# A change to a kernel

A Trainium2 kernel in Tile for eight cores. Each change is traced through the code before it is run; then its result is given, and at the end why.

## The inputs

From the reference program:

~~~python
kernel_name = 'mk_seq_postln_d1_jaxref_r4_d93ed7'
~~~

The reference program's inputs, by name, type and shape, before any split over the cores:

~~~text
L0_attn_x: bfloat16 [2, 2048, 256]
L0_attn_w_dw: bfloat16 [256, 3]
L0_attn_w_pw: bfloat16 [256, 256]
L0_attn_w_qkv: bfloat16 [768, 256]
L0_attn_w_o: bfloat16 [256, 256]
L0_attn_w_gate: bfloat16 [256, 256]
L0_attn_b_gate: bfloat16 [256]
L0_attn_ln_g: bfloat16 [256]
L0_attn_ln_b: bfloat16 [256]
L0_attn_w_moe_gate: bfloat16 [4, 256]
L0_attn_w1: bfloat16 [4, 1024, 256]
L0_attn_b1: bfloat16 [4, 1024]
L0_attn_w2: bfloat16 [4, 256, 1024]
L0_attn_b2: bfloat16 [4, 256]
L0_ffn_W_router: bfloat16 [256, 8]
L0_ffn_b_router: bfloat16 [8]
L0_ffn_W1: bfloat16 [8, 256, 1024]
L0_ffn_b1: bfloat16 [8, 1024]
L0_ffn_W2: bfloat16 [8, 1024, 256]
L0_ffn_b2: bfloat16 [8, 256]
~~~

## The kernel

This version passes the check below. Parts that the changes do not touch are left out, as marked.

~~~python
import numpy as np
import ml_dtypes
import concourse.bass as bass
from concourse import mybir
from concourse.libnrt import PhysicalAddress, logical_to_physical_core_id
from concourse.kernels.custom_comms.operand import get_peer_info
BF = mybir.dt.bfloat16
F32 = mybir.dt.float32
I32 = mybir.dt.int32
U32 = mybir.dt.uint32
ACT = mybir.ActivationFunctionType
ALU = mybir.AluOpType
AX = mybir.AxisListType
ENGT = mybir.EngineType
NOSYNC = mybir.DependencyInfo(mybir.DependencyClass.NoSync, mybir.DependencyReason.DATA)
ALL8 = [list(range(8))]
NPBF = ml_dtypes.bfloat16
T = 512
NB = 4
D = 256
HB = 2
HT = 256
def input_shard_spec():
    return {
        "L0_attn_w1": (("core_a", "core_b"), "hbm", None),
        "L0_attn_w2": (("core_a", "core_b"), None, "hbm"),
    }
def _tables():
# ... lines 29 to 35 left out
    cs = np.zeros((4, 128, 2, T), np.float32)
# ... lines 37 to 44 left out
    ident = np.eye(128)
# ... lines 46 to 51 left out
    con1 = np.concatenate(
        [np.tile(causal, (1, 4)), np.tile((causal - 1) * 1e30, (1, 4)), bd, bd], axis=1
# ... lines 54 to 65 left out
    even = ((d // 16) % 2 == 0).astype(np.float32)
# ... lines 67 to 76 left out
def _peer(arm, q):
    ph = logical_to_physical_core_id(arm.logical - arm.logical % 8 + q, arm.node_id_4)
    return PhysicalAddress.from_phys(ph, node_id=arm.node_id_4)
def _engines(src, dst):
    return bin(get_peer_info(src, dst).peer_dma_mask).count("1")
def kernel(tc, ins, outs):
    from contextlib import ExitStack
    with ExitStack() as es:
        _body(tc, ins, outs, es)
def _body(tc, ins, outs, es):
    from contextlib import ExitStack
    nc = tc.nc
    V, S, G, PE = nc.vector, nc.scalar, nc.gpsimd, nc.tensor
# ... lines 90 to 99 left out
    def ct(shape, dt, name, tag=None):
        return cp.tile(shape, dt, name=name, tag=tag or name)
    def wt(shape, dt, name, tag=None, bufs=2):
        return wk.tile(shape, dt, name=name, tag=tag or name, bufs=bufs)
    def pmm(shape, dt=F32):
        return ps.tile(shape, dt, name="mm", tag="mm", bufs=3)
    turns = {"tr": 0, "acc": 0}
    def pone(name, i, shape, dt=F32):
        return ps.tile(shape, dt, name=name + str(i), tag=name + str(i), bufs=1)
    def ptr(shape, dt=BF):
        turns["tr"] ^= 1
        return pone("tr", turns["tr"], shape, dt)
    def pacc(shape, dt=F32):
        turns["acc"] ^= 1
        return pone("acc", turns["acc"], shape, dt)
    def pfa(shape, dt=F32):
        return ps.tile(shape, dt, name="fa", tag="fa", bufs=1)
    def behind(m, first):
        tc.add_manual_dep(m.ins, first.ins.name, NOSYNC, reason="first write of the bank")
# ... lines 119 to 122 left out
    x_tok = ct([128, NB, D], BF, "x_tok")
    nc.sync.dma_start(out=x_tok[:], in_=x[bass.ds(pid * T, T), :].rearrange("(b p) d -> p b d", p=128))
    wpn = ct([128, 2, D], BF, "wpn")
    nc.scalar.dma_start(out=wpn[:], in_=ins["L0_attn_w_pw"].rearrange("(b p) d -> p b d", p=128))
    wdw = ct([128, 2, 3], BF, "wdw")
    nc.gpsimd.dma_start(out=wdw[:], in_=ins["L0_attn_w_dw"].rearrange("(k p) j -> p k j", p=128))
    x_h = ct([3, D], BF, "x_h")
    nc.sync.dma_start(out=x_h[:], in_=x[bass.ds((pid * T + 4093) % 4096, 3), :])
    wqn = ct([128, 6, D], BF, "wqn", "wqn")
    nc.scalar.dma_start(out=wqn[:], in_=ins["L0_attn_w_qkv"].rearrange("(b p) d -> p b d", p=128))
    pc = ct([128, 12], F32, "pc")
    nc.sync.dma_start(out=pc[:], in_=pc_d[bass.ds(pid * 128, 128), :])
    w1s = ct([128, 4, D], BF, "w1s")
    nc.sync.dma_start(out=w1s[:], in_=ins["L0_attn_w1"].rearrange("a (b p) d -> p (a b) d", p=128))
    cs = ct([128, 2, T], BF, "cs")
    nc.sync.dma_start(out=cs[:].rearrange("p a t -> p (a t)"), in_=cs_d[bass.ds((pid % 4) * 128, 128), :])
    w2s = ct([128, 2, 512], BF, "w2s")
    nc.sync.dma_start(out=w2s[:], in_=ins["L0_attn_w2"].rearrange("a (k p) f -> p (a k) f", p=128))
    con1 = ct([128, 1296], BF, "con1")
    nc.sync.dma_start(out=con1[:], in_=con1_d[:, :])
    won = ct([128, 2, D], BF, "won")
    nc.sync.dma_start(out=won[:], in_=ins["L0_attn_w_o"].rearrange("(b p) d -> p b d", p=128))
    wgn = ct([128, 2, D], BF, "wgn")
    nc.sync.dma_start(out=wgn[:], in_=ins["L0_attn_w_gate"].rearrange("(b p) d -> p b d", p=128))
    bg = ct([128, D], BF, "bg")
    G.memset(bg[:], 0.0)
    nc.sync.dma_start(out=bg[0:1, :], in_=ins["L0_attn_b_gate"].rearrange("(a d) -> a d", a=1))
    vr = ct([128, 128], BF, "vr")
    G.memset(vr[:], 0.0)
    nc.sync.dma_start(out=vr[112:114, :], in_=ins["L0_attn_ln_g"].rearrange("(f p) -> f p", p=128))
    nc.sync.dma_start(out=vr[114:116, :], in_=ins["L0_attn_ln_b"].rearrange("(f p) -> f p", p=128))
    nc.sync.dma_start(out=vr[0:32, :], in_=ins["L0_attn_b1"].rearrange("e (f p) -> (e f) p", p=128))
    nc.sync.dma_start(out=vr[32:96, :], in_=ins["L0_ffn_b1"].rearrange("e (f p) -> (e f) p", p=128))
    nc.sync.dma_start(out=vr[116:124, :], in_=ins["L0_attn_w_moe_gate"].rearrange("e (f p) -> (e f) p", p=128))
    b2a = ct([128, D], BF, "b2a")
    G.memset(b2a[:], 0.0)
    nc.sync.dma_start(out=b2a[0:4, :], in_=ins["L0_attn_b2"][:, :])
    b2f = ct([128, D], BF, "b2f")
    G.memset(b2f[:], 0.0)
    nc.sync.dma_start(out=b2f[0:8, :], in_=ins["L0_ffn_b2"][:, :])
    con2 = ct([128, 928], BF, "con2")
    nc.sync.dma_start(out=con2[:], in_=con2_d[:, :])
    conf = ct([128, 136], F32, "conf")
    nc.sync.dma_start(out=conf[:], in_=conf_d[:, :])
    wr_b = ct([128, 2, 8], BF, "wr_b")
    nc.sync.dma_start(out=wr_b[:], in_=ins["L0_ffn_W_router"].rearrange("(k p) e -> p k e", p=128))
    br_b = ct([128, 8], BF, "br_b")
    nc.sync.dma_start(out=br_b[:], in_=ins["L0_ffn_b_router"].rearrange("(a d) -> a d", a=1).to_broadcast([128, 8]))
    ident = idt[:, 0:128]
    rot = idt[:, 128:256]
    cmask = con1[:, 0:512]
# ... lines 174 to 183 left out
    hm0, hm1 = pc[:, 0:1], pc[:, 1:2]
    even, odd = pc[:, 2:3], pc[:, 3:4]
    rmask = pc[:, 4:12]
    zbf = ct([128, 512], BF, "zbf")
# ... lines 188 to 194 left out
    wdf = ct([128, 2, 3], F32, "wdf")
    wpd = ct([128, 3, 2, D], BF, "wpd")
    wqT = ct([128, 2, 768], BF, "wqT", "wqT")
    wrT = ct([128, 2, 512], BF, "wrT")
    xT = ct([128, 2, 515], BF, "xT", "xT")
    x1T = ct([128, 2, 513], BF, "x1T")
    wsh = ct([128, 2, 1024], BF, "wsh")
    W8a = ct([128, 8, 1024], BF, "W8a")
    W8b = ct([128, 8, 1024], BF, "W8b")
    qT = ct([128, 2, T], BF, "qT", "qT")
    kT = ct([128, 2, T], BF, "kT")
    kTm = ct([128, 2, 2, T], BF, "kTm", "kTm")
    kt = ct([128, NB, D], BF, "kt", "kt")
    snd = ct([128, 34], F32, "snd")
    rcv = ct([128, 8, 34], F32, "rcv")
    woT = ct([128, 2, D], BF, "woT")
    wgT = ct([128, 2, D], BF, "wgT")
    vc = ct([128, 128], F32, "vc")
    wmg = ct([128, 2, 4], BF, "wmg")
    wr = ct([128, 2, 8], F32, "wr")
    br = ct([128, 8], F32, "br")
    wheel = [0]
    def bank(shape, dt=F32):
        wheel[0] += 1
        return (pmm, pmm, pmm, ptr, ptr, pfa)[wheel[0] % 6](shape, dt)
    def keep(n, w=None):
        w = w or pfa([128, 512])
        for _ in range(n):
            PE.matmul(w[:], zbf[:, 0:128], zbf[:], start=True, stop=True)
    warm = wt([128, 1], F32, "warm")
    S.activation(warm[:], nhalf[:, 0:1], ACT.Exp)
    keep(10)
    V.tensor_copy(wdf[:], wdw[:])
    pw = [ptr([128, 2, 128]) for _ in range(2)]
    for k in range(2):
        for b in range(2):
            PE.transpose(pw[k][:, b, :], wpn[:, b, k * 128 : k * 128 + 128], ident)
    px = [pmm([128, NB, 128], BF) for _ in range(2)]
    for k in range(2):
        for b in range(NB):
            PE.transpose(px[k][:, b, :], x_tok[:, b, k * 128 : k * 128 + 128], ident)
    ph = pmm([128, 2, 4], BF)
    for k in range(2):
        PE.transpose(ph[:, k, 0:3], x_h[0:3, k * 128 : k * 128 + 128], ident[0:3, 0:3])
    for j in range(3):
        V.tensor_scalar(wpd[:, j, 0, :], pw[0][:].rearrange("p b t -> p (b t)"), wdf[:, 0, j : j + 1], None, ALU.mult)
        S.activation(wpd[:, j, 1, :], pw[1][:].rearrange("p b t -> p (b t)"), ACT.Copy, scale=wdf[:, 1, j : j + 1])
    V.tensor_copy(xT[:, 0, 3:515], px[0][:].rearrange("p b t -> p (b t)"))
    S.copy(xT[:, 1, 3:515], px[1][:].rearrange("p b t -> p (b t)"))
    V.tensor_scalar(xT[:, :, 0:3], ph[:, :, 0:3], hm0, None, ALU.mult)
    def qkw(which, mat, tp):
        lo = which * 2
        for k in range(2):
            for b in range(2):
                PE.matmul(tp[:, k, b, :], wqn[:, lo + b, k * 128 : k * 128 + 128], mat, start=True, stop=True)
        return tp
    def qkw_e(which, dst, tp, eng):
        lo = which * 2
        eng(dst[:, :, lo * 128 : lo * 128 + 256], tp[:].rearrange("p k b t -> p k (b t)"))
    def sq(name, i):
        return pone(name, i, [128, 2, 2, 128])
    keep(3)
    k0 = qkw(1, ident, sq("acc", 0))
    k1 = qkw(1, rot, sq("acc", 1))
    qkw_e(1, wqT, k0, V.tensor_copy)
    qkw_e(1, wrT, k1, S.copy)
    v0 = qkw(2, ident, pfa([128, 2, 2, 128]))
    qkw_e(2, wqT, v0, V.tensor_copy)
    def share(i, tp):
        for h in range(2):
            for u in range(4):
                if i == 0:
                    src = w1s[:, u, h * 128 : h * 128 + 128]
                else:
                    fb, k = divmod(h * 4 + u, 2)
                    src = w2s[:, k, fb * 128 : fb * 128 + 128]
                PE.transpose(tp[h][:, u * 128 : u * 128 + 128], src, ident)
    def share_send(i):
        dst = (W8a, W8b)[i]
        with tc.collective(replica_groups=ALL8, shared_outs=[dst[:]], sems=1) as cc:
            inc = cc.remote_dma_broadcast_einops(dst[:], wsh[:, i, :], remote_sem=cc.sems[0], repeat="R p f -> S p R f")
            cc.wait_inc(cc.sems[0], inc, acquire=[dst[:]])
    def conv(c0, n, m):
        p_ = pmm([128, 257])
        for k in range(2):
            for j in range(3):
                PE.matmul(p_[:, 0:n], wpd[:, j, k, m * 128 : m * 128 + 128], xT[:, k, c0 + j : c0 + j + n], start=(k == 0 and j == 0), stop=False)
        PE.matmul(p_[:, 0:n], ident, xT[:, m, c0 + 2 : c0 + 2 + n], start=False, stop=True)
        (S.copy if m == 0 else V.tensor_copy)(x1T[:, m, c0 : c0 + n], p_[:, 0:n])
    conv(0, 257, 0)
    q0 = qkw(0, ident, sq("tr", 0))
    q1 = qkw(0, rot, sq("tr", 1))
    qkw_e(0, wqT, q0, V.tensor_copy)
    qkw_e(0, wrT, q1, S.copy)
    conv(0, 257, 1)
    s0 = [pone("acc", h, [128, 512], BF) for h in range(2)]
    share(0, s0)
    V.tensor_copy(wsh[:, 0, 0:512], s0[0][:])
    S.copy(wsh[:, 0, 512:1024], s0[1][:])
    share_send(0)
    conv(257, 256, 0)
    conv(257, 256, 1)
    def proj(which, c, mat, p_):
        off = which * 256 + c * 128
        for k in range(2):
            PE.matmul(p_[:], mat[:, k, off : off + 128], x1T[:, k, 1:513], start=(k == 0), stop=(k == 1))
        return p_
    def rope_t0(R, c):
        R["t0", c] = wt([128, T], BF, "rp0", None, 4)
        V.tensor_tensor(R["t0", c][:], R["p", c, 0][:], cs[:, 0, :], ALU.mult)
    def rope_p1(R, c):
        R["p1", c] = wt([128, T], BF, "rp1", None, 3)
        S.copy(R["p1", c][:], R["p", c, 1][:])
    def rope_z(R, c):
        t1 = wt([128, T], BF, "rpt")
        V.tensor_tensor(t1[:], R["p1", c][:], cs[:, 1, :], ALU.mult)
        z = wt([128, T], BF, "rpz")
        V.tensor_tensor(z[:], R["t0", c][:], t1[:], ALU.add)
        zm = wt([128, T], BF, "rpm")
        V.tensor_scalar(zm[:], z[:], 0.0, None, ALU.min)
        R["r", c] = wt([128, T], BF, "rpp")
        S.activation(R["r", c][:], z[:], ACT.Relu)
        R["e", c] = wt([128, T], BF, "rpe")
        S.activation(R["e", c][:], zm[:], ACT.Exp)
    def rope_phi(R, c, dst):
        V.tensor_tensor(dst[:, c, :], R["r", c][:], R["e", c][:], ALU.add)
    K_, Q_ = {}, {}
    K_["p", 0, 1] = proj(1, 0, wrT, pmm([128, T]))
    K_["p", 0, 0] = proj(1, 0, wqT, pmm([128, T]))
    K_["p", 1, 1] = proj(1, 1, wrT, pmm([128, T]))
    K_["p", 1, 0] = proj(1, 1, wqT, pone("acc", 1, [128, T]))
    pv = []
    for h in range(2):
        p_ = pone("tr", h, [128, 2, D])
        for i in range(2):
            b = h * 2 + i
            for k in range(2):
                PE.matmul(p_[:, i, :], x1T[:, k, 1 + b * 128 : 129 + b * 128], wqT[:, k, 512:768], start=(k == 0), stop=(k == 1))
        pv.append(p_)
    rope_p1(K_, 0)
    rope_t0(K_, 0)
    rope_p1(K_, 1)
    Q_["p", 0, 1] = proj(0, 0, wrT, pmm([128, T]))
    Q_["p", 0, 0] = proj(0, 0, wqT, pmm([128, T]))
    Q_["p", 1, 1] = proj(0, 1, wrT, pmm([128, T]))
    Q_["p", 1, 0] = proj(0, 1, wqT, pone("acc", 0, [128, T]))
    rope_z(K_, 0)
    rope_t0(K_, 1)
    rope_z(K_, 1)
    rope_phi(K_, 0, kT)
    for c in range(2):
        S.copy(va[:, c * 2 : c * 2 + 2, :, 0:16], pv[c][:].rearrange("p b (h m) -> p b h m", m=16))
    rope_t0(Q_, 0)
    rope_p1(Q_, 0)
    rope_phi(K_, 1, kT)
    s1 = [pfa([128, 512], BF), pone("acc", 1, [128, 512], BF)]
    share(1, s1)
    h1c = wt([128, 2], F32, "h1c")
    V.tensor_scalar(h1c[:], x1T[:, :, 0], hm0, None, ALU.mult)
    V.scalar_tensor_tensor(x1T[:, :, 0], x1T[:, :, 1], hm1, h1c[:], ALU.mult, ALU.add)
    rope_p1(Q_, 1)
    dT = ct([128, 2, T], BF, "dT", "w1s")
    tk = [pone("tr", h, [128, 2, 2, 128], BF) for h in range(2)]
    for h in range(2):
        for i in range(2):
            for c in range(2):
                PE.transpose(tk[h][:, i, c, :], kT[:, c, (h * 2 + i) * 128 : (h * 2 + i) * 128 + 128], ident)
    V.tensor_copy(kt[:, 0:2].rearrange("p b d -> p (b d)"), tk[0][:].rearrange("p b c t -> p (b c t)"))
    S.copy(kt[:, 2:4].rearrange("p b d -> p (b d)"), tk[1][:].rearrange("p b c t -> p (b c t)"))
    for c in range(2):
        G.tensor_scalar(kTm[:, 1, c, :], kT[:, c, :], odd, None, ALU.mult)
    G.tensor_tensor(dT[:], x1T[:, :, 1:513], x1T[:, :, 0:512], ALU.subtract)
    def state(n, p_):
        for c in range(2):
            for b in range(n):
                PE.matmul(p_[:, c, :], kt[:, b, c * 128 : c * 128 + 128], va[:, b, c * 8 : c * 8 + 8, :].rearrange("p h m -> p (h m)"), start=(b == 0), stop=(b == n - 1))
        return p_
    p_ = state(NB, pone("tr", 0, [128, 2, 136]))
    rope_z(Q_, 0)
    stm = wt([128, 272], F32, "stm", bufs=1)
    V.tensor_tensor(stm[:], p_[:].rearrange("p c f -> p (c f)"), bd2, ALU.mult)
    rope_t0(Q_, 1)
    V.tensor_reduce(snd[:].rearrange("p (c m) -> p c m", c=2), stm[:].rearrange("p (c h m) -> p c m h", c=2, m=17), AX.X, ALU.add)
    with tc.collective(replica_groups=ALL8, shared_outs=[rcv[:]], sems=1) as cc:
        inc = cc.remote_dma_broadcast_einops(rcv[:], snd[:], remote_sem=cc.sems[0], repeat="R p f -> S p R f")
        cc.wait_inc(cc.sems[0], inc, acquire=[rcv[:]])
    sl = ct([128, 3, 272], BF, "sl", "wqn")
    def prefix(j, p_):
        state(j + 1, p_)
        V.tensor_tensor(sl[:, j, :], p_[:].rearrange("p c f -> p (c f)"), bd2, ALU.mult)
    rope_z(Q_, 1)
    for c in range(2):
        S.activation(kTm[:, 0, c, :], kT[:, c, :], ACT.Copy, scale=even)
    rope_phi(Q_, 0, qT)
    S.copy(wsh[:, 1, 0:512], s1[0][:])
    S.copy(wsh[:, 1, 512:1024], s1[1][:])
    share_send(1)
    wT = [pone("tr", 1, [128, 2, 2, 128], BF), pone("acc", 1, [128, 2, 2, 128], BF)]
    for src, tp in ((wgn, wT[0]), (won, wT[1])):
        for k in range(2):
            for b in range(2):
                PE.transpose(tp[:, k, b, :], src[:, b, k * 128 : k * 128 + 128], ident)
    rope_phi(Q_, 1, qT)
    prefix(0, pone("tr", 0, [128, 2, 136]))
    for tp, dst, sc in ((wT[0], wgT, 1.0), (wT[1], woT, 0.5)):
        S.activation(dst[:].rearrange("p k e -> p (k e)"), tp[:].rearrange("p k b t -> p (k b t)"), ACT.Copy, scale=sc)
    keep(6)
    gate = ct([128, NB, D], BF, "gate", "w2s")
    def gates_(h):
        p_ = pfa([128, 2, D])
        for i in range(2):
            b = h * 2 + i
            for k in range(2):
                PE.matmul(p_[:, i, :], dT[:, k, b * 128 : b * 128 + 128], wgT[:, k, :], start=(k == 0), stop=False)
            PE.matmul(p_[:, i, :], ones_r0, bg[:], start=False, stop=True)
        S.activation(gate[:, h * 2 : h * 2 + 2, :].rearrange("p b d -> p (b d)"), p_[:].rearrange("p b d -> p (b d)"), ACT.Tanh, scale=0.5)
    x2 = ct([128, NB, D], F32, "x2")
    tp = pone("tr", 1, [128, 128], BF)
    PE.transpose(tp[:], vr[:], ident)
    S.copy(vc[:], tp[:])
    S.copy(wmg[:], tp[:, 116:124].rearrange("p (e k) -> p k e", k=2))
    G.tensor_copy(wr[:], wr_b[:])
    G.tensor_copy(br[:], br_b[:])
    hT = ct([128, 2, T], BF, "hT", "xT")
    gw = ct([128, NB, 4], F32, "gw")
    acc = ct([128, NB, D], F32, "acc")
    gwp = ct([128, NB, 128], BF, "gwp")
    G.memset(gwp[:].rearrange("p b e -> p (b e)"), 0.0)
    def rstd(mv, n):
        rs = wt([128, n], F32, "brs%d" % n)
        V.tensor_scalar(rs[:], mv, 1e-5, None, ALU.add)
        G.tensor_tensor(rs[:], rs[:], nhalf[:, 0:n], ALU.pow)
        return rs
    def stats(mv, src):
        st = wt([128, 6], F32, "bst")
        V.bn_stats(st[:], src)
        V.bn_aggr(mv, st[:])
    A = {}
    def hold(n):
        for _ in range(n):
            yield
    def blk(b):
        return slice(b * 128, b * 128 + 128)
    def scores(b, groups, bank, soft):
        bs = blk(b)
        if ("sT", b) not in A:
            A["sT", b] = wt([128, 4, 512], BF, "sT", "st4", 4)
        sT = A["sT", b]
        P_ = {i: bank([128, 4, 128], F32) for i in groups}
        for i in groups:
            if i in soft:
                PE.matmul(P_[i][:].rearrange("p a t -> p (a t)"), ident, negm, start=True, stop=False, skip_group_check=True)
        for i in groups:
            for c in range(2):
                for j in range(2):
                    PE.matmul(P_[i][:, c * 2 + j, :], kTm[32 * i : 32 * i + 32, j, c, bs], qT[32 * i : 32 * i + 32, c, bs], start=i not in soft, stop=True, skip_group_check=True)
        for i in groups:
            p_ = P_[i][:].rearrange("p a t -> p (a t)")
            if i in soft:
                S.activation(sT[:, i, :], p_, ACT.Relu)
            else:
                V.tensor_tensor(sT[:, i, :], p_, cmask, ALU.mult)
    sp = ct([128, 272], BF, "sp")
    def before():
        rw = wt([128, 8, 34], F32, "stm", bufs=1)
        V.tensor_tensor(rw[:], rcv[:], rmask.unsqueeze(2).to_broadcast([128, 8, 34]), ALU.mult)
        pre = wt([128, 34], F32, "pre")
        V.tensor_reduce(pre[:], rw[:].rearrange("p r m -> p m r"), AX.X, ALU.add)
        for c in range(2):
            V.tensor_tensor(
                sp[:, c * 136 : c * 136 + 136].rearrange("p (h m) -> p h m", m=17),
                bd2[:, 0:136].rearrange("p (h m) -> p h m", m=17),
                pre[:, c * 17 : c * 17 + 17].unsqueeze(1).to_broadcast([128, 8, 17]),
                ALU.mult,
            )
    w1f = ct([128, 16, 1024], BF, "w1f")
    w2f = ct([128, 64, D], BF, "w2f")
    G.tensor_copy(w1f[0:1, :, 0], W8b[0:1, 7, 0:16])
    G.tensor_copy(w2f[0:1, 0:64:8, 0], W8b[0:1, 6, 0:8])
    for e in range(8):
        nc.sync.dma_start(out=w1f[:, e * 2 : e * 2 + 2, :], in_=ins["L0_ffn_W1"][e].rearrange("(k p) f -> p k f", p=128))
        nc.sync.dma_start(out=w2f[:, e * 8 : e * 8 + 8, :], in_=ins["L0_ffn_W2"][e].rearrange("(b p) d -> p b d", p=128))
    def values(b, bank):
        bs = blk(b)
        sT = A["sT", b]
        av = bank([128, 272], F32)
        first = PE.matmul(av[:], ident, zbf[:, 0:272], start=True, stop=False, skip_group_check=True)
        if b > 0:
            for c in range(2):
                PE.matmul(av[:, c * 136 : c * 136 + 136], qT[:, c, bs], sl[:, b - 1, c * 136 : c * 136 + 136], start=False, stop=False, skip_group_check=True)
        for i in range(4):
            for c in range(2):
                for j in range(2):
                    h = c * 8 + i * 2 + j
                    PE.matmul(av[:, h * 17 : h * 17 + 17], sT[:, i, (c * 2 + j) * 128 : (c * 2 + j) * 128 + 128], va[:, b, h, :], start=False, stop=False, skip_group_check=True)
        for c in range(2):
            PE.matmul(av[:, c * 136 : c * 136 + 136], qT[:, c, bs], sp[:, c * 136 : c * 136 + 136], start=False, stop=(c == 1), skip_group_check=True)
        A["av", b] = av
    def divide(b):
        avv = A["av", b][:].rearrange("p (h m) -> p h m", m=17)
        rd = wt([128, 16], F32, "rd")
        V.tensor_scalar(rd[:], avv[:, :, 16], 1e-6, None, ALU.add)
        V.reciprocal(rd[:], rd[:])
        at = wt([128, 16, 16], BF, "at")
        V.tensor_tensor(at[:], avv[:, :, 0:16], rd[:].unsqueeze(2).to_broadcast([128, 16, 16]), ALU.mult)
        A["at", b] = at
    def turn_at(b):
        at = A["at", b]
        tp = ptr([128, 2, 128])
        for k in range(2):
            PE.transpose(tp[:, k, :], at[:].rearrange("p h m -> p (h m)")[:, k * 128 : k * 128 + 128], ident)
        A["ap", b] = tp
    def turned_at(b, copy):
        aT = wt([128, 2, 128], BF, "aT")
        copy(aT[:], A["ap", b][:])
        A["aT", b] = aT
    def project(b, bank):
        aT = A["aT", b]
        po = bank([128, 2, D], F32)
        for k in range(2):
            PE.matmul(po[:, 1, k * 128 : k * 128 + 128], x1T[:, k, 1 + b * 128 : 129 + b * 128], ident, start=True, stop=True, skip_group_check=True)
        for k in range(2):
            PE.matmul(po[:, 0, :], aT[:, k, :], woT[:, k, :], start=(k == 0), stop=(k == 1), skip_group_check=True)
        A["po", b] = po
    def residual(hf, part):
        b0 = hf * HB
        if part == 0:
            A["go"] = [wt([128, D], F32, "go", "rpz") for _ in range(2)]
            A["mv", hf] = wt([128, 2, 2], F32, "bmv")
            A["st"] = [wt([128, 6], F32, "bst") for _ in range(2)]
        for i in range(2):
            b = b0 + i
            po, go, st = A["po", b], A["go"][i], A["st"][i]
            if part == 0:
                V.scalar_tensor_tensor(go[:], gate[:, b, :], 1.0, po[:, 0, :], ALU.add, ALU.mult)
            elif part == 1:
                V.tensor_tensor(x2[:, b, :], go[:], po[:, 1, :], ALU.add)
            elif part == 2:
                V.bn_stats(st[:], x2[:, b, :])
            else:
                V.bn_aggr(A["mv", hf][:, i, :], st[:])
    def scale(hf):
        mv = A["mv", hf]
        rs = rstd(mv[:, :, 1], 2)
        nb = wt([128, 2], F32, "nb")
        V.scalar_tensor_tensor(nb[:], mv[:, :, 0], -1.0, rs[:], ALU.mult, ALU.mult)
        A["rs", hf], A["nb", hf] = rs, nb
    def hidden(b, eng):
        hf, i = divmod(b, 2)
        rs, nb = A["rs", hf], A["nb", hf]
        xh = wt([128, D], BF, "xh")
        if eng is S:
            S.activation(xh[:], x2[:, b, :], ACT.Identity, bias=nb[:, i : i + 1], scale=rs[:, i : i + 1])
        else:
            V.tensor_scalar(xh[:], x2[:, b, :], rs[:, i : i + 1], nb[:, i : i + 1], ALU.mult, ALU.add)
        A["xh", b] = xh
    def hidden_t(b):
        xh = A["xh", b]
        tp = ptr([128, 2, 128])
        for k in range(2):
            PE.transpose(tp[:, k, :], xh[:, k * 128 : k * 128 + 128], ident)
        A["xp", b] = tp
    def hidden_e(b, eng):
        bs, tp = blk(b), A["xp", b]
        for k in range(2):
            if eng is S:
                S.activation(hT[:, k, bs], tp[:, k, :], ACT.Identity, bias=vc[:, 114 + k : 115 + k], scale=vc[:, 112 + k : 113 + k])
            else:
                V.tensor_scalar(hT[:, k, bs], tp[:, k, :], vc[:, 112 + k : 113 + k], vc[:, 114 + k : 115 + k], ALU.mult, ALU.add)
    def gating(hf):
        b0 = hf * HB
        bb = slice(b0, b0 + 2)
        lp = pfa([128, 2, 4], F32)
        for i in range(2):
            for k in range(2):
                PE.matmul(lp[:, i, :], hT[:, k, (b0 + i) * 128 : (b0 + i) * 128 + 128], wmg[:, k, :], start=(k == 0), stop=(k == 1))
        yield
        mx = wt([128, 2], F32, "mx")
        V.tensor_reduce(mx[:], lp[:], AX.X, ALU.max)
        lg = wt([128, 2, 4], F32, "lg")
        V.tensor_tensor(lg[:], lp[:], mx[:].unsqueeze(2).to_broadcast([128, 2, 4]), ALU.subtract)
        yield from hold(3)
        th = wt([128, 2, 4], F32, "th")
        S.activation(th[:], lg[:], ACT.Tanh, scale=0.5)
        yield from hold(2)
        de = wt([128, 2, 4], F32, "de")
        V.tensor_scalar(de[:], th[:], -1.0, 1.0, ALU.mult, ALU.add)
        V.reciprocal(de[:], de[:])
        ex = wt([128, 2, 4], F32, "ex")
        V.scalar_tensor_tensor(ex[:], th[:], 1.0, de[:], ALU.add, ALU.mult)
        yield
        sm = wt([128, 2], F32, "sm")
        V.tensor_reduce(sm[:], ex[:], AX.X, ALU.add)
        V.reciprocal(sm[:], sm[:])
        V.tensor_tensor(gw[:, bb, :], ex[:], sm[:].unsqueeze(2).to_broadcast([128, 2, 4]), ALU.mult)
        V.tensor_copy(gwp[:, bb, 0:4], gw[:, bb, :])
        yield from hold(8)
        tp = pfa([128, 2, 128], BF)
        for i in range(2):
            PE.transpose(tp[:, i, :], gwp[:, b0 + i, :], ident)
        yield
        gT = wt([128, 2, 128], BF, "gT")
        V.tensor_copy(gT[:], tp[:])
        yield from hold(4)
        p_ = pfa([128, 2, D])
        for i in range(2):
            PE.matmul(p_[:, i, :], gT[:, i, :], b2a[:], start=True, stop=False)
            PE.matmul(p_[:, i, :], ident, x_tok[:, b0 + i, :], start=False, stop=True)
        yield
        for i in range(2):
            V.tensor_tensor(acc[:, b0 + i, :], p_[:, i, :], x2[:, b0 + i, :], ALU.add)
            yield
    def tail():
        prefix(2, ptr([128, 2, 136], F32))
        yield
        scores(3, (0, 1), ptr, ())
        yield from hold(7)
        scores(3, (2, 3), ptr, ())
        yield from hold(7)
        values(2, ptr)
        yield
        yield
        divide(2)
        values(3, ptr)
        turn_at(2)
        yield
# ... lines 621 to 626 left out
        yield
        project(2, ptr)
        yield from hold(2)
        project(3, ptr)
        yield
        for part in range(4):
            residual(1, part)
            yield from hold(2)
        scale(1)
        yield from hold(10)
        hidden(2, V)
# ... lines 638 to 647 left out
    H = {}
    def moe_up(m, c):
        hf, e = divmod(m, 4)
        t0 = hf * HT
        if c == 0:
            H[m] = wt([128, 8, HT], BF, "hid", "st4", 4)
        hid = H[m]
        p_ = pmm([128, 2, HT])
        for u in range(2):
            fb = c * 2 + u
            R, fi = 2 * e + fb // 4, fb % 4
            for k in range(2):
                PE.matmul(p_[:, u, :], W8a[:, R, k * 512 + fi * 128 : k * 512 + fi * 128 + 128], hT[:, k, t0 : t0 + HT], start=(k == 0), stop=(k == 1))
        for u in range(2):
            fb = c * 2 + u
            S.activation(hid[:, fb, :], p_[:, u, :], ACT.Silu, bias=vc[:, e * 8 + fb : e * 8 + fb + 1])
    def moe_down(m, c):
        hf, e = divmod(m, 4)
        if c == 0:
            H["y", m] = pacc([128, 2, D])
        hid, y = H[m], H["y", m]
        i = c // 2
        b = hf * HB + i
        for fb in range(c % 2 * 4, c % 2 * 4 + 4):
            R, fi = 2 * e + fb // 4, fb % 4
            PE.matmul(y[:, i, :], hid[:, fb, i * 128 : i * 128 + 128], W8b[:, R, fi * 256 : fi * 256 + 256], start=(fb == 0), stop=(fb == 7))
        if c == 3 and m < 7:
            for i in range(2):
                moe_acc(m, i)
    def moe_acc(m, i):
        hf, e = divmod(m, 4)
        b = hf * HB + i
        V.scalar_tensor_tensor(acc[:, b, :], H["y", m][:, i, :], gw[:, b, e : e + 1], acc[:, b, :], ALU.mult, ALU.add)
    x3 = ct([128, NB, D], F32, "x3", "kTm")
    x3b = ct([128, NB, D], BF, "x3b", "qT")
    wgt = ct([128, NB, 8], F32, "wgt")
    mine = ct([128, NB, D], BF, "mine", "kt")
    ENG = {"P": (PE, ENGT.PE), "A": (S, ENGT.Activation), "V": (V, ENGT.DVE)}
    yTs = ct([128, 3, 2, HT], BF, "yTs", "wqT")
    G.memset(yTs[:].rearrange("p i a b -> p (i a b)"), 0.0)
    TW = ct([128, 2, 2, 8, 2], BF, "TW")
    for hf in range(2):
        G.tensor_copy(TW[:, hf], tokc)
    regs = {}
    for key, (eng, _) in ENG.items():
        one = eng.alloc_register("one" + key)
        eng.reg_mov(one, 1)
        two = eng.alloc_register("two" + key)
        eng.reg_mov(two, 2)
        st = eng.alloc_register("st" + key)
        eng.reg_mov(st, 256 if key == "A" else 128)
        regs[key] = (one, two, st)
    def normed(hf, dst, lag):
        b0 = hf * HB
        mv = wt([128, 2, 2], F32, "bmv2")
        for i in range(2):
            stats(mv[:, i, :], acc[:, b0 + i, :])
            yield
        rs = rstd(mv[:, :, 1], 2)
        yield from hold(3 + 4 * lag)
        for i in range(2):
            V.tensor_scalar(dst[:, b0 + i, :], acc[:, b0 + i, :], mv[:, i, 0:1], rs[:, i : i + 1], ALU.subtract, ALU.mult)
            yield
    def route(hf, q, bank):
# ... lines 712 to 727 left out
        yield from hold(1 + 2 * lag)
        x3Tf = wt([128, 2, 2, 128], F32, "x3Tf", "rpt")
        S.copy(x3Tf[:].rearrange("p a b c -> p (a b c)"), tpf[:].rearrange("p a b c -> p (a b c)"))
        yield from hold(2 + 2 * lag)
        lp = bank([128, 2, 8], F32)
# ... lines 733 to 738 left out
        lo = wt([128, 2, 8], F32, "lo")
        V.tensor_tensor(lo[:], lp[:], br[:].unsqueeze(1).to_broadcast([128, 2, 8]), ALU.add)
        for i in range(2):
            V.max(m8[:, i, :], lo[:, i, :])
# ... lines 743 to 750 left out
        tt = wt([128, 2], F32, "tt")
        S.activation(tt[:], df[:], ACT.Tanh, scale=0.5)
        yield from hold(1 + 2 * lag)
        ww = wt([128, 2, 2], F32, "ww")
        V.tensor_scalar(ww[:, :, 1], tt[:], 0.5, 0.5, ALU.mult, ALU.add)
        V.tensor_scalar(ww[:, :, 0], tt[:], -0.5, 0.5, ALU.mult, ALU.add)
        yield
        wa = wt([128, 2, 2, 8], F32, "wa")
        for j in range(2):
            for i in range(2):
                V.tensor_scalar(wa[:, j, i, :], iota8, i8f[:, i, j : j + 1], ww[:, i, j : j + 1], ALU.is_equal, ALU.mult)
            yield
        V.tensor_tensor(wgt[:, b0 : b0 + 2, :], wa[:, 0], wa[:, 1], ALU.add)
        M = wt([128, 2, 8], BF, "M")
        V.tensor_scalar(M[:], wgt[:, b0 : b0 + 2, :], 0.0, None, ALU.is_gt)
# ... lines 766 to 777 left out
        ov = wt([1, 8], F32, "ov")
        V.tensor_scalar(ov[:], cr[0:1, 2, :], 128.0, 127.0, ALU.is_gt, ALU.mult)
        V.tensor_scalar(cnt[:, 8:16], ov[:], 1.0, None, ALU.add)
        r1 = wt([128, 2, 8], F32, "r1")
        V.scalar_tensor_tensor(r1[:], cr[:, 0:2, :], 1.0, M[:], ALU.add, ALU.mult)
        q["r1"] = r1
        wtp = bank([128, 2, 128], BF)
# ... lines 785 to 803 left out
    def onehot(i, half=None):
        q, e = Q[i // 8], i % 8
        if half != 1:
            q["P", e] = wt([128, 2, HT], BF, "P", "rp0", 4)
        P = q["P", e]
        for tb in (0, 1) if half is None else (half,):
            V.tensor_scalar(P[:, tb, :], iota1, q["r1"][:, tb, e : e + 1], None, ALU.is_equal)
    def gather_x(i):
        q, e = Q[i // 8], i % 8
        n1 = q["sh"]["P"][e][0]
        b0, P = q["hf"] * HB, q["P", e]
        xp = pone("tr", 0, [128, 2, HT])
        for k in range(2):
            for tb in range(2):
                PE.matmul(xp[:, k, :].shape_from_register(n1), x3b[:, b0 + tb, k * 128 : k * 128 + 128], P[:, tb, :].shape_from_register(n1), start=(tb == 0), stop=(tb == 1))
        xe = wt([128, 2, HT], BF, "xe", "rp1", 3)
        n2 = q["sh"]["A"][e][1]
        S.activation(xe[:].shape_from_register(n2), xp[:].shape_from_register(n2), ACT.Copy)
        q["xe", e] = xe
    def gather_t(i):
        q, e = Q[i // 8], i % 8
        P = q["P", e]
        twp = pone("tr" if i == 0 else "acc", 1, [128, 2, 2])
        for sb in range(2):
            for tb in range(2):
                PE.matmul(twp[:, sb, :], P[:, tb, sb * 128 : sb * 128 + 128], TW[:, q["hf"], tb, e, :], start=(tb == 0), stop=(tb == 1))
        q["tw", e] = twp
    def slots(i):
        q, e = Q[i // 8], i % 8
        tw = wt([128, 2, 2], F32, "tw", None, 3)
        S.copy(tw[:], q["tw", e][:])
        q["tw", e] = tw
    def scatter(i):
        q, e = Q[i // 8], i % 8
        tw = q["tw", e]
        PT = wt([128, HT], BF, "PT", None, 4)
        V.tensor_scalar(PT[:], iota1, tw[:, 0, 0:1], tw[:, 0, 1:2], ALU.is_equal, ALU.mult)
        PT2 = wt([128, HT], BF, "PT2", None, 4)
        G.tensor_scalar(PT2[:], iota1, tw[:, 1, 0:1], tw[:, 1, 1:2], ALU.is_equal, ALU.mult)
        q["PT", e] = (PT, PT2)
    def up(i, c):
# ... lines 845 to 853 left out
        for u in range(2):
            fb = c * 2 + u
            for k in range(2):
                PE.matmul(p_[:, u, :].shape_from_register(n1["P"]), w1f[:, e * 2 + k, fb * 128 : fb * 128 + 128], xe[:, k, :].shape_from_register(n1["P"]), start=(k == 0), stop=(k == 1))
        for u in range(2):
            fb = c * 2 + u
# ... lines 860 to 862 left out
            else:
                V.tensor_scalar(hid[:, fb, :].shape_from_register(n1["V"]), p_[:, u, :].shape_from_register(n1["V"]), bias, 0.0, ALU.add, ALU.max)
    def down(i, c):
        q, e = Q[i // 8], i % 8
        sh = q["sh"]
        hid = q["hid", e]
        n1 = {k: sh[k][e][0] for k in sh}
        yT = yTs[:, e % 3]
        if c == 0:
            q["yp", e] = pone("acc", 0, [128, 2, HT])
        yp = q["yp", e]
        k = c // 2
        for fb in range(c % 2 * 4, c % 2 * 4 + 4):
            PE.matmul(yp[:, k, :].shape_from_register(n1["P"]), w2f[:, e * 8 + fb, k * 128 : k * 128 + 128], hid[:, fb, :].shape_from_register(n1["P"]), start=(fb == 0), stop=(fb == 7))
        if c == 3:
            n2 = sh["A"][e][1]
            S.activation(yT.shape_from_register(n2), yp[:].shape_from_register(n2), ACT.Copy)
    def turn(i):
        q, e = Q[i // 8], i % 8
        n2 = q["sh"]["P"][e][1]
        yT = yTs[:, e % 3]
        ys = pone("tr", 1, [128, 2, 2, 128])
        for k in range(2):
            PE.matmul(ys[:, 0, k, :], yT[:, k, 0:128], ident, start=True, stop=True)
        for k in range(2):
            PE.matmul(ys[:, 1].shape_from_register(n2), yT[:, k, 128:256], id0[:, 128 - 128 * k : 384 - 128 * k].rearrange("p (a s) -> p a s", a=2).shape_from_register(n2), start=(k == 0), stop=(k == 1))
        q["ys", e] = ys
    def turned(i):
        q, e = Q[i // 8], i % 8
        n2 = q["sh"]["V"][e][1]
        ys = q["ys", e]
        yb = wt([128, 2, 2, 128], BF, "yb", "rpm", 2)
        S.copy(yb[:, 0], ys[:, 0])
        V.tensor_copy(yb[:, 1].shape_from_register(n2), ys[:, 1].shape_from_register(n2))
        q["yb", e] = yb
    def comb(i):
# ... lines 899 to 902 left out
        if e == 0:
            q["fa"] = pfa([128, 2, D])
            first = PE.matmul(q["fa"][:, 0, :], q["wT"][:, 0, :], b2f[:], start=True, stop=False, skip_group_check=True)
            behind(PE.matmul(q["fa"][:, 1, :], q["wT"][:, 1, :], b2f[:], start=False, stop=False, skip_group_check=True), first)
        fa = q["fa"]
        for tb in range(2):
# ... lines 909 to 912 left out
    def finish(q):
        hf, fa = q["hf"], q["fa"]
        b0 = hf * HB
        for tb in range(2):
            V.tensor_tensor(acc[:, b0 + tb, :], fa[:, tb, :], x3[:, b0 + tb, :], ALU.add)
            yield
        yield from normed(hf, mine, 1)
    def deliver(hf):
# ... lines 921 to 925 left out
                r = arm.logical % 8
                if r != 0:
                    me = get_peer_info(arm.pa, _peer(arm, 0))
                    cc.remote_dma(allo[:, r, bb], mine[:, bb], remote_sem=cc.sems[0], pid=me.peer_pid, routing_id=me.peer_routing_id, dma_engine_mask=me.peer_dma_mask)
                else:
                    cc.wait_entry_barrier(synchronizes=[allo[:, :, bb]])
                    cc.wait_inc(cc.sems[0], sum(_engines(_peer(arm, q_), arm.pa) for q_ in range(1, 8)), acquire=[allo[:, :, bb]])
        for c in range(b0, b0 + 2):
            nc.sync.dma_start(out=orow[:, :, c, :], in_=allo[:, :, c])
    Q = {0: {}, 1: {}}
    side, gates = [], []
    def slot(n=1):
        for _ in range(n):
            for line in (side, gates):
                if line and next(line[0], line) is line:
                    line.pop(0)
    def drain():
        while side or gates:
            slot()
    def at(f, i, *a):
        if 0 <= i < 16:
            f(i, *a)
    scores(0, (0, 1, 2, 3), bank, (1, 2, 3))
    before()
    scores(1, (0, 1, 2, 3), bank, (1, 2, 3))
    values(0, pacc)
    gates_(0)
    divide(0)
    values(1, pacc)
    divide(1)
    turn_at(0)
    turned_at(0, S.copy)
    keep(2)
    turn_at(1)
    turned_at(1, S.copy)
    project(0, pmm)
    project(1, pmm)
    S.activation(warm[:], pc[:, 0:1], ACT.Silu)
    gates_(1)
    for part in range(4):
        residual(0, part)
    scores(2, (0, 1), ptr, (0, 1))
    scale(0)
    hidden(0, V)
    hidden(1, V)
    prefix(1, pacc([128, 2, 136]))
    keep(5)
    hidden_t(0)
    hidden_t(1)
    hidden_e(0, V)
    hidden_e(1, S)
    scores(2, (2, 3), bank, (2, 3))
    turns["acc"] = 1
    gates.append(gating(0))
    side.append(tail())
    for m in range(-1, 8):
        if m == 3:
            while side:
                slot()
            gates.append(gating(1))
        if m == 4:
            side.append(route(0, Q[0], ptr))
        for c in range(4):
            if m + 1 < 8:
                moe_up(m + 1, c)
                slot(2 if m < 2 else 1)
            if m == 6 and c == 3:
                drain()
                onehot(0)
            if m == 7:
                if c == 0:
                    gather_x(0)
                    onehot(1)
                else:
                    up(0, c - 1)
                if c == 2:
                    gather_t(0)
                    gather_x(1)
            if c == 3 and m in (0, 4):
                while gates:
                    slot()
            if m >= 0:
                moe_down(m, c)
                slot(2 if m < 2 or m == 3 else 1)
    up(0, 3)
    slots(0)
    onehot(2)
    side.append(route(1, Q[1], pmm))
    for i in range(0, 18):
        for c in range(4):
# ... lines 1016 to 1042 left out
~~~

## The check

Each version is built for the chip and then run in the instruction-level simulator with its race detector on. The run must end, and the outputs must be finite and agree with the reference within bounds. A version can fail by a data race, a semaphore race, a deadlock, NaN or inf, wrong values, a read of memory that it has not written, or a refusal by the build. The simulator fills memory that was never written with NaN and refuses most reads of bytes that still belong to an earlier tile. Tile gives a tile its slot at its first write; tiles of one tag take their slots in the order in which the code first writes them, while other ready work may be reordered; a deadlock over slots is found when the kernel is built.

## Change 1, to the kernel above

~~~diff
--- before.py
+++ after.py
@@ -216,7 +216,7 @@
     wheel = [0]
     def bank(shape, dt=F32):
         wheel[0] += 1
-        return (pmm, pmm, pmm, ptr, ptr, pfa)[wheel[0] % 6](shape, dt)
+        return (pmm, pmm, pmm, ptr, ptr)[wheel[0] % 5](shape, dt)
     def keep(n, w=None):
         w = w or pfa([128, 512])
         for _ in range(n):
@@ -305,11 +305,14 @@
     def rope_p1(R, c):
         R["p1", c] = wt([128, T], BF, "rp1", None, 3)
         S.copy(R["p1", c][:], R["p", c, 1][:])
+    def rope_t1(R, c):
+        R["t1", c] = wt([128, T], BF, "rpt")
+        V.tensor_tensor(R["t1", c][:], R["p1", c][:], cs[:, 1, :], ALU.mult)
     def rope_z(R, c):
-        t1 = wt([128, T], BF, "rpt")
-        V.tensor_tensor(t1[:], R["p1", c][:], cs[:, 1, :], ALU.mult)
-        z = wt([128, T], BF, "rpz")
-        V.tensor_tensor(z[:], R["t0", c][:], t1[:], ALU.add)
+        R["z", c] = wt([128, T], BF, "rpz")
+        V.tensor_tensor(R["z", c][:], R["t0", c][:], R["t1", c][:], ALU.add)
+    def rope_e(R, c):
+        z = R["z", c]
         zm = wt([128, T], BF, "rpm")
         V.tensor_scalar(zm[:], z[:], 0.0, None, ALU.min)
         R["r", c] = wt([128, T], BF, "rpp")
@@ -338,9 +341,13 @@
     Q_["p", 0, 0] = proj(0, 0, wqT, pmm([128, T]))
     Q_["p", 1, 1] = proj(0, 1, wrT, pmm([128, T]))
     Q_["p", 1, 0] = proj(0, 1, wqT, pone("acc", 0, [128, T]))
+    rope_t1(K_, 0)
+    rope_t0(K_, 1)
     rope_z(K_, 0)
-    rope_t0(K_, 1)
+    rope_t1(K_, 1)
+    rope_e(K_, 0)
     rope_z(K_, 1)
+    rope_e(K_, 1)
     rope_phi(K_, 0, kT)
     for c in range(2):
         S.copy(va[:, c * 2 : c * 2 + 2, :, 0:16], pv[c][:].rearrange("p b (h m) -> p b h m", m=16))
@@ -370,35 +377,37 @@
                 PE.matmul(p_[:, c, :], kt[:, b, c * 128 : c * 128 + 128], va[:, b, c * 8 : c * 8 + 8, :].rearrange("p h m -> p (h m)"), start=(b == 0), stop=(b == n - 1))
         return p_
     p_ = state(NB, pone("tr", 0, [128, 2, 136]))
+    rope_t1(Q_, 0)
     rope_z(Q_, 0)
     stm = wt([128, 272], F32, "stm", bufs=1)
     V.tensor_tensor(stm[:], p_[:].rearrange("p c f -> p (c f)"), bd2, ALU.mult)
-    rope_t0(Q_, 1)
+    rope_e(Q_, 0)
     V.tensor_reduce(snd[:].rearrange("p (c m) -> p c m", c=2), stm[:].rearrange("p (c h m) -> p c m h", c=2, m=17), AX.X, ALU.add)
     with tc.collective(replica_groups=ALL8, shared_outs=[rcv[:]], sems=1) as cc:
         inc = cc.remote_dma_broadcast_einops(rcv[:], snd[:], remote_sem=cc.sems[0], repeat="R p f -> S p R f")
         cc.wait_inc(cc.sems[0], inc, acquire=[rcv[:]])
+    for c in range(2):
+        S.activation(kTm[:, 0, c, :], kT[:, c, :], ACT.Copy, scale=even)
     sl = ct([128, 3, 272], BF, "sl", "wqn")
     def prefix(j, p_):
         state(j + 1, p_)
         V.tensor_tensor(sl[:, j, :], p_[:].rearrange("p c f -> p (c f)"), bd2, ALU.mult)
+    keep(4, pone("tr", 0, [128, 512]))
+    wT = pone("tr", 1, [128, 2, 2, 2, 128], BF)
+    for i, src in enumerate((wgn, won)):
+        for k in range(2):
+            for b in range(2):
+                PE.transpose(wT[:, i, k, b, :], src[:, b, k * 128 : k * 128 + 128], ident)
+    rope_t0(Q_, 1)
+    rope_t1(Q_, 1)
     rope_z(Q_, 1)
-    for c in range(2):
-        S.activation(kTm[:, 0, c, :], kT[:, c, :], ACT.Copy, scale=even)
     rope_phi(Q_, 0, qT)
-    S.copy(wsh[:, 1, 0:512], s1[0][:])
-    S.copy(wsh[:, 1, 512:1024], s1[1][:])
-    share_send(1)
-    wT = [pone("tr", 1, [128, 2, 2, 128], BF), pone("acc", 1, [128, 2, 2, 128], BF)]
-    for src, tp in ((wgn, wT[0]), (won, wT[1])):
-        for k in range(2):
-            for b in range(2):
-                PE.transpose(tp[:, k, b, :], src[:, b, k * 128 : k * 128 + 128], ident)
+    rope_e(Q_, 1)
+    for i, (dst, sc) in enumerate(((wgT, 1.0), (woT, 0.5))):
+        S.activation(dst[:].rearrange("p k e -> p (k e)"), wT[:, i].rearrange("p k b t -> p (k b t)"), ACT.Copy, scale=sc)
+    prefix(0, pone("tr", 0, [128, 2, 136]))
     rope_phi(Q_, 1, qT)
-    prefix(0, pone("tr", 0, [128, 2, 136]))
-    for tp, dst, sc in ((wT[0], wgT, 1.0), (wT[1], woT, 0.5)):
-        S.activation(dst[:].rearrange("p k e -> p (k e)"), tp[:].rearrange("p k b t -> p (k b t)"), ACT.Copy, scale=sc)
-    keep(6)
+    keep(4, pone("tr", 0, [128, 512]))
     gate = ct([128, NB, D], BF, "gate", "w2s")
     def gates_(h):
         p_ = pfa([128, 2, D])
@@ -469,11 +478,12 @@
             )
     w1f = ct([128, 16, 1024], BF, "w1f")
     w2f = ct([128, 64, D], BF, "w2f")
-    G.tensor_copy(w1f[0:1, :, 0], W8b[0:1, 7, 0:16])
-    G.tensor_copy(w2f[0:1, 0:64:8, 0], W8b[0:1, 6, 0:8])
-    for e in range(8):
-        nc.sync.dma_start(out=w1f[:, e * 2 : e * 2 + 2, :], in_=ins["L0_ffn_W1"][e].rearrange("(k p) f -> p k f", p=128))
-        nc.sync.dma_start(out=w2f[:, e * 8 : e * 8 + 8, :], in_=ins["L0_ffn_W2"][e].rearrange("(b p) d -> p b d", p=128))
+    def load_ffn():
+        G.tensor_copy(w1f[0:1, :, 0], W8b[0:1, 7, 0:16])
+        G.tensor_copy(w2f[0:1, 0:64:8, 0], W8b[0:1, 6, 0:8])
+        for e in range(8):
+            nc.sync.dma_start(out=w1f[:, e * 2 : e * 2 + 2, :], in_=ins["L0_ffn_W1"][e].rearrange("(k p) f -> p k f", p=128))
+            nc.sync.dma_start(out=w2f[:, e * 8 : e * 8 + 8, :], in_=ins["L0_ffn_W2"][e].rearrange("(b p) d -> p b d", p=128))
     def values(b, bank):
         bs = blk(b)
         sT = A["sT", b]
@@ -684,7 +694,6 @@
     mine = ct([128, NB, D], BF, "mine", "kt")
     ENG = {"P": (PE, ENGT.PE), "A": (S, ENGT.Activation), "V": (V, ENGT.DVE)}
     yTs = ct([128, 3, 2, HT], BF, "yTs", "wqT")
-    G.memset(yTs[:].rearrange("p i a b -> p (i a b)"), 0.0)
     TW = ct([128, 2, 2, 8, 2], BF, "TW")
     for hf in range(2):
         G.tensor_copy(TW[:, hf], tokc)
@@ -947,6 +956,10 @@
             f(i, *a)
     scores(0, (0, 1, 2, 3), bank, (1, 2, 3))
     before()
+    S.copy(wsh[:, 1, 0:512], s1[0][:])
+    S.copy(wsh[:, 1, 512:1024], s1[1][:])
+    share_send(1)
+    load_ffn()
     scores(1, (0, 1, 2, 3), bank, (1, 2, 3))
     values(0, pacc)
     gates_(0)
@@ -982,6 +995,7 @@
         if m == 3:
             while side:
                 slot()
+            V.memset(yTs[:].rearrange("p i a b -> p (i a b)"), 0.0)
             gates.append(gating(1))
         if m == 4:
             side.append(route(0, Q[0], ptr))
~~~

### Trace

1. The diff in order.
- `bank` loses `pfa`; the wheel goes modulo 5 over PSUM tags mm (3), tr0, tr1.
- `rope_z` is split into `rope_t1` (tag rpt), `rope_z` (rpz) and `rope_e` (rpm, rpp, rpe).
- The K calls are reordered, with t0(K,1) earlier.
- The Q calls are reordered, with t0(Q,1) later; the kTm[:,0] writes move up; `wT` becomes one tr1 tile; two `keep(4, tr0)` calls replace `keep(6)`; the s1 copies and `share_send(1)` leave.
- The FFN load becomes `load_ffn()`.
- The G memset of yTs goes; a V memset appears at m == 3.
- After `before()`: the s1 copies, `share_send(1)`, `load_ffn()`.

2. Rope values, K side. The calls run t1(0), t0(1), z(0), t1(1), e(0), z(1), e(1). z(0) reads R["t0",0], made before the Q projections, and R["t1",0]; z(1) reads t0(1) and t1(1), both made by then. e(c) reads R["z",c], and phi(0), phi(1) follow e(1). Every key exists before its read.

3. Q side. t0(0), p1(0) and p1(1) come earlier, as printed. Then t1(0), z(0), e(0); later t0(1), t1(1), z(1), phi(0), e(1), phi(1). All sources are present, and both halves of qT are written before `scores(0)`.

4. Slots of the rope tags: can two live tiles exceed a count?
- rpt (2): K0, K1, Q0, Q1. Q0 needs K0, last read in z(K,0).
- rpz (2): Q0 needs z(K,0), last read in e(K,0); Q1 needs z(K,1), read in e(K,1).
- rpp and rpe (2): Q0 needs phi(K,0), Q1 needs phi(K,1); both precede e(Q,0).
- rp1 (3): Q1 is the fourth and needs K0, read by t1(K,0) earlier.
- rp0 (4): four tiles, no reuse here.

Each release comes earlier in the code than the next owner's write. No cycle forms.

5. The acc banks. K's p(1,0) is in acc1, read by t0(K,1), then s1[1] takes acc1. Q's p(1,0) is in acc0, read by the delayed t0(Q,1). The next acc0 writer is `values(1, pacc)`, far later. The delay holds a bank that no nearer code wants.

6. s1 now lives across `scores(0)`: is fa or acc1 asked for meanwhile? s1[0] is in fa, s1[1] in acc1. From `share(1, s1)` to the new copies the code has the tk transposes (tr0, tr1), state (tr0), both keeps (tr0 passed as `w`), wT (tr1), prefix(0) (tr0), the vr transpose (tr1) and `scores(0)`. `gates_` is only defined there. The wheel no longer yields fa. After the copies, `values(0, pacc)` flips acc from 0 to 1 and takes acc1, and `gates_(0)` takes fa; both follow the copies in code. Had the wheel kept fa, the old `scores(1)` entry would also have come after the copies.

7. The wheel by hand.
- `scores(0)`: counts 1 to 4 give mm, mm, tr1, tr0. Four tiles are live in distinct banks. The two mm tiles are written in the order i=1, i=0, with no wait between them, since three slots exist.
- `scores(1)`: counts 5 to 8 give indices 0, 1, 2, 3: mm, mm, mm, tr1. The mm reuse needs the reads of `scores(0)`, emitted earlier.
- turn_at: tr0, tr1. `scores(2,(0,1),ptr)`: tr0, tr1. hidden_t: tr0, tr1.
- `scores(2,(2,3),bank)`: counts 9, 10 give tr0 and mm. The mm slot can need `project` banks, read by `residual(0)` before.

Calls of ptr through this stretch number 2+1+2+2+2+1 = 10, against 2+0+2+2+2+2 = 10 before. The toggle therefore enters `tail()` unchanged.

8. wT. [128,2,2,2,128] BF is 1024 elements of 2 bytes, 2048 bytes: exactly one bank, which the Trainium skill's PSUM page gives as 2 KiB. Eight transposes of 128 columns start at multiples of 256 bytes with even runs, so every pair is an aligned word. ScalarE reads wT[:,0] and wT[:,1] after all eight in code, and Tile serializes two engines on one bank. The index order (k, b, t) matches the former tiles. tr1's previous owner tk[1] is copied to kt first, and the next owner, the vr transpose, follows the reads.

9. The keeps on tr0. The tile [128,512] F32 is one bank. The first keep waits for the stm read of the state tile, the second for the prefix(0) read. Nothing reads the keep output. `w = w or pfa(...)` with a tile passed uses the tile if it is truthy; no printed line suggests otherwise.

10. yTs. Its tag wqT means the memset waits for the last proj and pv reads of wqT, long past. Size 3·2·256·2 = 3072 bytes, as wqT has 2·768·2. The first writer besides the memset is `down`, whose printed use is after the m loop; `turn` reads yT[:, k, 0:128] in full, past the register count. The memset at m == 3 runs once and precedes these in code, on V, a legal engine for SBUF. The zeros are still there.

11. Collectives. The order remains share_send(0), rcv, share_send(1). wsh[:,1] is filled by the S copies, which are ahead of the send. All eight cores run one program, so the order agrees between cores; each has its own `cc` semaphore. `before()` waits on rcv only, whose send does not depend on share_send(1).

12. load_ffn. G copies from W8b into w1f and w2f follow the acquire on W8b, then the DMAs overwrite those bytes after the copies. w1f is first read by `up(0, 0)` at m == 7, and w2f by `down`. W8b is first read by moe_down after the call. G later serves `rstd`; it waits for W8b but W8b's sender does not wait on rstd.

13. Moved kTm[:,0] and sl. The kTm[:,0] writes read kT, complete after phi(K,1), and precede scores. sl takes the wqn slot after the qkw reads. In wgT and woT the scales 1.0 and 0.5 stay paired. SBUF gains no tag.

14. Weighing. No fault was met. The riskiest access is s1 held in fa and acc1 across `scores(0)`; it is closed by the wheel `(pmm, pmm, pmm, ptr, ptr)` and by the copies standing before `values(0, pacc)` and `gates_(0)`. The forecast is a pass, with a small remainder for the left-out lines and the later W8b wait.

Verdict before the run: it passes the check (chance of passing: 87 in 100).

### Result

The version passed the check.

## Why change 1 passed

A near version read memory that it had not written, or went out of bounds:

~~~text
concourse.bass_interp.WorkerFailure: Worker process crashed during simulation: 1 (exit code 1), 2 (exit code 1), 3 (exit code 1), 5 (exit code 1), 7 (exit code 1), 8 (exit code 1)
Worker 1 raised RuntimeError: Attempt to read data for sbuf tensor W8b_171 (id: 38) accessed memory that's uninitialized
(The other workers' errors are in this exception's `raised`, and on stderr.)
~~~

From that version to this one:

~~~diff
--- before.py
+++ after.py
@@ -479,9 +479,10 @@
     w1f = ct([128, 16, 1024], BF, "w1f")
     w2f = ct([128, 64, D], BF, "w2f")
-    G.tensor_copy(w1f[0:1, :, 0], W8b[0:1, 7, 0:16])
-    G.tensor_copy(w2f[0:1, 0:64:8, 0], W8b[0:1, 6, 0:8])
-    for e in range(8):
-        nc.sync.dma_start(out=w1f[:, e * 2 : e * 2 + 2, :], in_=ins["L0_ffn_W1"][e].rearrange("(k p) f -> p k f", p=128))
-        nc.sync.dma_start(out=w2f[:, e * 8 : e * 8 + 8, :], in_=ins["L0_ffn_W2"][e].rearrange("(b p) d -> p b d", p=128))
+    def load_ffn():
+        G.tensor_copy(w1f[0:1, :, 0], W8b[0:1, 7, 0:16])
+        G.tensor_copy(w2f[0:1, 0:64:8, 0], W8b[0:1, 6, 0:8])
+        for e in range(8):
+            nc.sync.dma_start(out=w1f[:, e * 2 : e * 2 + 2, :], in_=ins["L0_ffn_W1"][e].rearrange("(k p) f -> p k f", p=128))
+            nc.sync.dma_start(out=w2f[:, e * 8 : e * 8 + 8, :], in_=ins["L0_ffn_W2"][e].rearrange("(b p) d -> p b d", p=128))
     def values(b, bank):
         bs = blk(b)
@@ -959,4 +960,5 @@
     S.copy(wsh[:, 1, 512:1024], s1[1][:])
     share_send(1)
+    load_ffn()
     scores(1, (0, 1, 2, 3), bank, (1, 2, 3))
     values(0, pacc)
~~~

The delicate place is the moved second share. `share_send(1)` now stands after `before()`, and it alone fills `W8b`, through `remote_dma_broadcast_einops(dst[:], ...)` and `cc.wait_inc(cc.sems[0], inc, acquire=[dst[:]])`. The declared wait executes nothing; this core's later reads and writes of the `acquire=` buffer wait for the count.

Code order therefore decides. The two seed copies, `G.tensor_copy(w1f[0:1, :, 0], W8b[0:1, 7, 0:16])` and `G.tensor_copy(w2f[0:1, 0:64:8, 0], W8b[0:1, 6, 0:8])`, must come after the send. In the near version they stood at the place where `w1f` is allocated, ahead of the moved send, so nothing made them wait and `W8b` had no writer yet: "sbuf tensor W8b_171 ... accessed memory that's uninitialized". That hunk pair wraps them in `load_ffn()` and calls it right after `share_send(1)`, so the copies wait for the count and the FFN loads, which overwrite the seeded bytes, follow them.

In the kernel before the change, `share_send(1)` already stood ahead of the inline copies. The long-held `s1` banks fa and acc1 stay safe because no `bank` call ahead of the `wsh` copies yields `pfa`, and the `wsh` copies precede `values(0, pacc)` and `gates_(0)`. The old wheel would have kept this too: its first `pfa` is count 5, in `scores(1)`, after the copies.

On a chip. No chip run of this version is shown, and a pass in the simulator leaves that open.

The trace in hindsight. The forecast was right. Step 12 decided it: the `W8b` copies follow the acquire. Step 14 ranked the held `s1` banks as the riskiest access instead; the near version shows the `W8b` read is the one that broke. Step 14 also credits the new wheel with closing that risk, though by step 6 the old one would not have asked for fa before the copies either. Step 7's count of `ptr` calls is right: the new wheel gives 2, 1, 2, 2, 2, 1 and the old one 2, 0, 2, 2, 2, 2, ten each, so the toggle enters `tail()` unchanged. Step 10 speaks of a "printed use" of `down`, but no call of `down` is printed; the printed m loop only shows that it is not called there. The result settles the doubt over `w = w or pfa(...)` in step 9.

To carry over. When a collective send is moved later, check that every read of its `acquire=` buffer, here the small seed copies ahead of the FFN loads, moves after it too, since only accesses later in the code wait for the count.
